# A change to a kernel

A Trainium2 kernel in raw Bass. Each change is traced through the code before it is run; then its result is given, and at the end why.

## The inputs

From the reference program:

~~~python
kernel_name = 'mk_vit_tower_postln_d1_tok_img1024_r4_4dbc27'
~~~

The reference program's inputs, by name, type and shape:

~~~text
x: float32 [8, 3, 256, 256]
L0_tok_scharr: float32 [2, 1, 3, 3]
L0_attn_Wq: float32 [256, 256]
L0_attn_bq: float32 [256]
L0_attn_Wk: float32 [256, 256]
L0_attn_bk: float32 [256]
L0_attn_Wv: float32 [256, 256]
L0_attn_bv: float32 [256]
L0_ffn_Wr: float32 [256, 8]
L0_ffn_W1: float32 [8, 256, 1024]
L0_ffn_W2: float32 [8, 1024, 256]
~~~

## The kernel

This version passes the check below. Parts that the changes do not touch are left out, as marked.

~~~python
from contextlib import ExitStack
import numpy as np
import concourse.bass as bass
from concourse import mybir
P = 128
ALU = mybir.AluOpType
ACT = mybir.ActivationFunctionType
AX_X = mybir.AxisListType.X
F32 = mybir.dt.float32
F32R = mybir.dt.float32r
BF16 = mybir.dt.bfloat16
U32 = mybir.dt.uint32
GRAY = (0.2989, 0.587, 0.114)
EPS = 1e-5
MASKED = -3.0e38
CAP_FACTOR = 1.25
NOWHERE = 1 << 20
def vit_tower_kernel(
    nc: bass.Bass,
    x: bass.AP,
    scharr: bass.AP,
    Wq: bass.AP,
# ... lines 23 to 31 left out
):
    B, CH, S, D = x.shape
    E, _, F = W1.shape
    DC, SC, FC = D // P, S // P, F // P
    T = B * S
    CAP = int(CAP_FACTOR * T / E)
    TAPS = 3
    REACH = P + 2
    SPAN = P + 4
    PAD_COLS = D + TAPS - 1
    ROW = D + 2
    SLOTS = [(i, min(P, CAP - i)) for i in range(0, CAP, P)]
    NS = len(SLOTS)
    SCALE = float(D) ** -0.5
    assert D == 2 * P and S == 2 * P and CH == 3 and F % P == 0
    dispatched = nc.dram_tensor("dispatched", [E * CAP, ROW], F32, kind="Internal").ap()
    out_rows = out.rearrange("b s d -> (b s) d")
    with ExitStack() as ctx:
        def sb(name, shape, dt=F32):
            return ctx.enter_context(nc.sbuf_tensor(name, shape, dt))
        def sem(name):
            return ctx.enter_context(nc.semaphore(name))
        bank = [ctx.enter_context(nc.psum_tensor(f"bank{i}", [P, 512], F32)) for i in range(8)]
        BIAS_OUT = 64
# ... lines 56 to 59 left out
        TAP_COLS = 2 * TAPS * TAPS
# ... lines 61 to 78 left out
        VG, XG, VCOLS = D, D + E, D + 2 * E + 2
        side = sb("side", [P, DC, VCOLS - D])
        const_gate = sb("const_gate", [P, E])
        WCOLS = DC * F + FC * D
        PIECE = WCOLS // 4
# ... lines 84 to 88 left out
        def halves(start, *dims):
            n = int(np.prod(dims))
            names = "abc"[:len(dims)]
            cut = f"p ({' '.join(names)}) -> p {' '.join(names)}"
            sizes = dict(zip(names, dims))
            return [t[:, start:start + n].rearrange(cut, **sizes) for t in (attn_hi, attn_lo)]
# ... lines 95 to 98 left out
        GRAY_AT = 3 * DC * S + DC * (D + VCOLS)
# ... lines 100 to 102 left out
        BAND = TAPS * 2 * SPAN
# ... lines 104 to 106 left out
        PIX, MASK, EIN = 2 * CH * SC * D, TAPS * SPAN, E * NS * ROW
# ... lines 108 to 133 left out
        rstd = sb("rstd", [P, 2, SC])
# ... lines 135 to 139 left out
        TR = 3
# ... lines 141 to 160 left out
        def hidden_halves(n):
            if n >= FC * (E - 1) + 2:
                c = slice((n % FC) * CAP, (n % FC + 1) * CAP)
                return w_hi[:, E % 2, c], w_lo[:, E % 2, c]
            return h_hi[:, n % 3, :], h_lo[:, n % 3, :]
# ... lines 166 to 170 left out
        def pick(b, s):
            return sums[:, s, :] if b == B - 1 else tokens_mem[:, s * CAP:(s + 1) * CAP]
        SUM_BANKS, TURNED, LAST_BANKS = (4, 5), ((2, 0), (2, D), (6, 0)), (3, 7, 4)
# ... lines 174 to 209 left out
        pool_step = sem("pool_step")
# ... lines 211 to 245 left out
        var_ready = sem("var_ready")
        rstd_ready = sem("rstd_ready")
        t_ready = sem("t_ready")
        lone_scale_ready = sem("lone_scale_ready")
        lone_ready = sem("lone_ready")
        lsub_ready = sem("lsub_ready")
# ... lines 252 to 271 left out
        BLANKS = 4
        KB = E * CAP // P // BLANKS
        L = B - 1
        @block.sync
        def _(sp):
            def load_picture(b):
                if b >= 2:
                    sp.wait_ge(gray_ready, b - 1)
                sp.dma_start(pix[:, b % 2].rearrange("p c s d -> p (c s) d"),
                             x[b].rearrange("c (s p) d -> p (c s) d", p=P)).then_inc(pix_in[b % 2], 16)
            def load_first(e):
                if e >= 2:
                    sp.wait_ge(w_lo_ready, 4 * (e - 1))
                sp.dma_start(w_raw[:, e % 2, 0:DC * F].rearrange("p (c f) -> p c f", c=DC),
                             W1[e].rearrange("(c p) f -> p c f", p=P)).then_inc(w_in[e % 2], 16)
            def load_second(e):
                sp.dma_start(w_raw[:, e % 2, DC * F:WCOLS].rearrange("p (c d) -> p c d", c=FC),
                             W2[e].rearrange("(c p) d -> p c d", p=P)).then_inc(w_in[e % 2], 16)
            def store_lone(b):
                sp.wait_ge(lone_ready, b + 1)
                sp.dma_start(out_rows[b * S:(b + 1) * S].rearrange("(s p) d -> p s d", p=P), lone[:, b % 2]
                             ).then_inc(lone_out[b % 2], 16)
            def load_rows(e):
                full = CAP // P
                sp.dma_start(ein[:, e, 0:full, :],
                             dispatched[e * CAP:e * CAP + full * P].rearrange("(j p) r -> p j r", p=P)
                             ).then_inc(ein_in[e], 16)
                sp.dma_start(ein[0:CAP - full * P, e, full, :],
                             dispatched[e * CAP + full * P:(e + 1) * CAP]).then_inc(ein_in[e], 16)
            def fill_table(k):
                sp.dma_start(dispatched_w[:, k * KB:(k + 1) * KB, :],
                             blank[:, :].unsqueeze(1).broadcast_to([P, KB, ROW])).then_inc(blanked, 16)
            sp.dma_start(wq[:, :, :], Wq.rearrange("(p c) d -> p c d", c=DC)).then_inc(attn_w_in, 16)
            sp.dma_start(wk[:, :, :], Wk.rearrange("(p c) d -> p c d", c=DC)).then_inc(attn_w_in, 16)
            sp.dma_start(pix[:, 0, :, 0, :], x[0, :, 0:P, :].rearrange("c p d -> p c d")).then_inc(first_pix, 16)
            sp.dma_start(pix[:, 0, :, 1, :], x[0, :, P:S, :].rearrange("c p d -> p c d")).then_inc(pix_in[0], 16)
            sp.dma_start(wv[:, :, :], Wv.rearrange("(c p) d -> p c d", p=P)).then_inc(wv_in, 16)
            sp.dma_start(wr[:, :, :], Wr.rearrange("(c p) e -> p c e", p=P)).then_inc(wr_in, 16)
            load_picture(1)
            for c in range(DC):
                sp.dma_start(bvc[:, c:c + 1], bv[c * P:(c + 1) * P].rearrange("(p o) -> p o", o=1)
                             ).then_inc(consts_in, 16)
            sp.dma_start(bvb[:, :], bv.rearrange("(o d) -> o d", o=1).broadcast_to([P, D])).then_inc(consts_in, 16)
            load_picture(2)
            load_picture(3)
            sp.wait_ge(pool_const, 2)
            for i in range(B + 2):
                if i < 2:
                    fill_table(2 * i)
                    fill_table(2 * i + 1)
                if i + 4 < B:
                    load_picture(i + 4)
                if 2 <= i < 6:
                    load_first((i - 2) // 2) if i % 2 == 0 else load_second((i - 2) // 2)
                if i >= 2:
                    store_lone(i - 2)
                if i == L:
                    for b in range(L - 1 - TR, L - 1):
                        sp.wait_ge(rows_out[b % TR], 16 * SC * (b // TR + 1))
                    load_rows(0)
            for i in range(TR):
                sp.wait_ge(rows_out[i], 16 * SC * len(range(i, B, TR)))
            for e in (1, 0, *range(2, E)):
                if e == 0:
                    sp.wait_ge(early_turned, 1)
                load_rows(e)
            for e in range(2, E):
                load_first(e)
                load_second(e)
            for i in range(2):
                sp.wait_ge(lone_out[i], 16 * (B // 2))
                sp.wait_ge(z_out[i], 16 * NS * (E // 2))
        @block.gpsimd
        def _(pool):
            steps = [0]
            def step(ins):
                steps[0] += 1
                ins.then_inc(pool_step, 1)
            def settle():
                pool.wait_ge(pool_step, steps[0])
            def link(ins):
                step(ins)
                settle()
            link(pool.memset(tap_mask[:, :, :], 0.0))
            for dy in range(TAPS):
                pool.affine_select(out=tap_mask[:, dy], in_=tap_mask[:, dy],
                                   compare_op=ALU.not_equal, fill=1.0, base=TAPS - dy,
                                   pattern=[[-1, SPAN]], channel_multiplier=1).then_inc(mask_ready, 1)
            for half in (gray_hi, gray_lo):
                step(pool.memset(half[:, :, :, 0:1].bitcast(F32), 0.0))
                step(pool.memset(half[:, :, :, PAD_COLS - 1:PAD_COLS].bitcast(F32), 0.0))
            settle()
            step(pool.memset(avg[:, :], 1.0 / D))
            link(pool.memset(ident[:, :], 0.0))
            pool.affine_select(out=ident[:, :], in_=ident[:, :], compare_op=ALU.not_equal, fill=1.0,
                               base=0, pattern=[[-1, P]], channel_multiplier=1).then_inc(pool_const, 1)
            link(pool.memset(blank[:, :], 0.0))
            pool.memset(blank[:, D + 1:D + 2].bitcast(U32), NOWHERE).then_inc(pool_const, 1)
            step(pool.memset(causal[:, :], 0.0))
            step(pool.memset(tri[:, :], 1.0))
# ... lines 372 to 386 left out
            def scale_rows(b):
                pool.wait_ge(var_ready, b + 1)
                if b >= 2:
                    pool.wait_ge(t_ready, SC * (b - 1))
                    pool.wait_ge(lexp_ready, b - 1)
                link(pool.tensor_tensor(rstd[:, b % 2], ve[:, :], minus_half[:, 0:SC], ALU.pow))
                pool.tensor_tensor(nmr[:, b % 2], nmean[:, :], rstd[:, b % 2], ALU.mult).then_inc(rstd_ready, 1)
            def number_rows(b):
                if b >= TR:
                    pool.wait_ge(rows_out[b % TR], 16 * SC * (b // TR))
                step(pool.tensor_copy(trow[:, b % TR, :, D + 1:D + 2].bitcast(U32),
                                      token_id[:, SC * b:SC * b + SC].unsqueeze(2)))
            def scale_lone(b):
                link(pool.tensor_tensor(v2[:, :], rstd[:, b % 2], rstd[:, b % 2], ALU.mult))
                link(pool.tensor_tensor(v2n[:, :], v2[:, :], mv[:, :, 1], ALU.mult))
                link(pool.tensor_scalar(v2e[:, :], v2n[:, :], 1.0, EPS / 4, ALU.mult, ALU.add))
                if b >= 2:
                    pool.wait_ge(lone_ready, b - 1)
                pool.tensor_tensor(lone_scale[:, b % 2], v2e[:, :], minus_half[:, 0:SC], ALU.pow
                                   ).then_inc(lone_scale_ready, 1)
            def gate_tokens(b):
                pool.wait_ge(rowc_ready, b + 1)
                if b >= 2:
                    pool.wait_ge(onehot_ready, b - 1)
                pool.tensor_tensor(gate_in[:, b % 2], val[:, b % 2, :, XG:XG + E],
                                   const_gate[:, :].unsqueeze(1).broadcast_to([P, SC, E]), ALU.add
                                   ).then_inc(gate_in_ready, 1)
            def tally(b):
                pool.wait_ge(onehot_ready, b + 1)
                if b >= 1:
                    pool.wait_ge(tallied, b)
                link(pool.tensor_tensor(onehots[:, b + 1, :], onehots[:, b, :], onehot[:, b % 2, 0, :], ALU.add))
                pool.tensor_tensor(onehots[:, b + 1, :], onehots[:, b + 1, :], onehot[:, b % 2, 1, :], ALU.add
                                   ).then_inc(tallied, 1)
            def scatter(b):
                pool.wait_ge(slot_ready, b + 1)
                pool.wait_ge(factor_ready, b + 1)
                settle()
                if b == 0:
                    pool.wait_ge(blanked, 16 * BLANKS)
                if b == L - 1:
                    pool.wait_ge(ein_in[0], 32)
                for s in range(SC):
                    pool.indirect_dma_start(
                        dispatched, bass.IndirectOffsetOnAxis(ap=slot[:, b % TR, s:s + 1], axis=0),
                        trow[:, b % TR, s, :], None, bounds_check=E * CAP - 1, oob_is_err=False
                    ).then_inc(rows_out[b % TR], 16)
            def add_blue(b):
                pool.wait_ge(blue_ready, b - 1)
                pool.wait_ge(warm_ready, b - 1)
                pool.tensor_tensor(red[:, b % 2], red[:, b % 2], pix[:, b % 2, 2], ALU.add).then_inc(gray_ready, 1)
            for i in range(B):
                if i >= 1:
                    tally(i - 1)
                if i >= 2:
                    scatter(i - 2)
                gate_tokens(i)
                if i >= 1:
                    number_rows(i - 1)
                    scale_rows(i - 1)
                if i + 2 < B:
                    add_blue(i + 2)
                if i >= 1:
                    scale_lone(i - 1)
            number_rows(L)
            scale_rows(L)
            scatter(L - 1)
            scale_lone(L)
            scatter(L)
            def scale_out(e):
                pool.wait_ge(yvar_ready, e + 1)
                if e >= 2:
                    pool.wait_ge(z_ready, e - 1)
                link(pool.tensor_tensor(yrstd[:, e % 2], yve[:, :], minus_half[:, 0:NS], ALU.pow))
                pool.tensor_tensor(ynmr[:, e % 2], ynmean[:, :], yrstd[:, e % 2], ALU.mult).then_inc(yrstd_ready, 1)
            def scatter_tile(e, j):
                n = SLOTS[j][1]
                pool.indirect_dma_start(
                    out_rows, bass.IndirectOffsetOnAxis(ap=ein[0:n, e, j, D + 1:D + 2].bitcast(U32), axis=0),
                    z[0:n, e % 2, j, :], None, bounds_check=T - 1, oob_is_err=False
                ).then_inc(z_out[e % 2], 16)
            def scatter_out(e):
                if e == 0:
                    for i in range(2):
                        pool.wait_ge(lone_out[i], 16 * (B // 2))
                pool.wait_ge(z_ready, e + 1)
                for j in range(NS):
                    scatter_tile(e, j)
            for e in range(E - 1):
                scale_out(e)
                if e < E - 2:
                    scatter_out(e)
            def scale_last(j):
                e, c = E - 1, slice(j, j + 1)
                pool.wait_ge(yvar_ready, E + j)
                link(pool.tensor_tensor(yrstd[:, e % 2, c], yve[:, c], minus_half[:, c], ALU.pow))
                pool.tensor_tensor(ynmr[:, e % 2, c], ynmean[:, c], yrstd[:, e % 2, c], ALU.mult
                                   ).then_inc(yrstd_ready, 1)
            scale_last(0)
            scatter_out(E - 2)
            for j in range(NS):
                if j + 1 < NS:
# ... lines 489 to 492 left out
        def _(act):
            def scale_blue(b):
                act.wait_ge(pix_in[b % 2], 16 * (b // 2 + 1))
                act.activation(pix[:, b % 2, 2], pix[:, b % 2, 2], ACT.Copy, scale=GRAY[2] / GRAY[0]
                               ).then_inc(blue_ready, 1)
            def gray_high(b):
                act.wait_ge(gray_ready, b + 1)
                if b >= 2:
                    act.wait_ge(conv_done, DC * (b - 1))
                act.activation(gray_hi[:, b % 2, :, 1:D + 1], red[:, b % 2], ACT.Copy).then_inc(gray_hi_ready, 1)
            def band_high():
                act.wait_ge(band_ready, 2)
                act.activation(band_hi[:, :, :, :], band[:, :, :, :], ACT.Copy).then_inc(band_hi_ready, 1)
            def edges(b, c):
                if b >= 1:
                    act.wait_ge(xT_ready, b)
                act.wait_ge(conv_done, DC * b + c + 1)
                act.activation(edges_abs[:, c].rearrange("p f s -> p (f s)"), bank[c][:, :], ACT.Abs
                               ).then_inc(edges_ready, 1)
            def tokens_high(b):
                act.wait_ge(xT_ready, b + 1)
                if b >= 2:
                    act.wait_ge(scores_done, b - 1)
                act.activation(xT_hi[:, b % 2], xT[:, b % 2], ACT.Copy).then_inc(xT_hi_ready, 1)
# ... lines 517 to 524 left out
            def project_values(b):
                act.wait_ge(v_done, b + 1)
                if b >= 2:
                    act.wait_ge(attn_done, b - 1)
                    act.wait_ge(gate_in_ready, b - 1)
                for s in range(SC):
                    act.activation(val[:, b % 2, s, :], bank[s][:, 0:VCOLS - 2], ACT.Copy)
            def row_constant(b):
                if b >= 1:
                    act.wait_ge(nbias_ready, SC * b)
                for s in range(SC):
                    ins = act.activation(rowc[:, s:s + 1], bank[s][:, VCOLS - 2:VCOLS - 1], ACT.Identity,
                                         bias=bias_dot[:, 0:1], scale=SCALE)
                ins.then_inc(rowc_ready, 1)
            def probs(b):
                if b >= 1:
                    act.wait_ge(pT_done, b)
                for s in range(SC):
                    n = (s + 1) * P
                    act.wait_ge(nbias_ready, SC * b + s + 1)
                    ins = act.activation(prob[:, s, 0:n], score[:, s, 0:n], ACT.Exp, bias=nbias[:, s:s + 1],
                                         scale=-1.0, accum_out=psumr[:, b % 2, s:s + 1])
                ins.then_inc(probs_ready, 1)
            def prob_t(b):
                act.wait_ge(pT_done, b + 1)
                if b >= 1:
                    act.wait_ge(attn_done, b)
                act.activation(probT[:, :], bank[7][:, 0:S + P], ACT.Copy).then_inc(probT_ready, 1)
            def norm_rows(b):
                act.wait_ge(rstd_ready, b + 1)
                if b >= TR:
                    act.wait_ge(rows_out[b % TR], 16 * SC * (b // TR))
                for s in range(SC):
                    act.activation(trow[:, b % TR, s, 0:D], resid[:, b % 2, s, :], ACT.Identity,
                                   bias=nmr[:, b % 2, s:s + 1], scale=rstd[:, b % 2, s:s + 1]).then_inc(t_ready, 1)
            def norm_lone(b):
                act.wait_ge(lone_scale_ready, b + 1)
                act.wait_ge(t_ready, SC * (b + 1))
                if b >= 2:
                    act.wait_ge(lone_out[b % 2], 16 * (b // 2))
                for s in range(SC):
                    ins = act.activation(lone[:, b % 2, s, :], trow[:, b % TR, s, 0:D], ACT.Copy,
                                         scale=lone_scale[:, b % 2, s:s + 1])
                ins.then_inc(lone_ready, 1)
            def route_exp(b):
                act.wait_ge(lsub_ready, b + 1)
                if b >= 1:
                    act.wait_ge(factor_ready, b)
                for s in range(SC):
                    ins = act.activation(lexp[:, s, :], lsub[:, s, :], ACT.Exp, scale=rstd[:, b % 2, s:s + 1],
                                         accum_out=lsum[:, s:s + 1])
                ins.then_inc(lexp_ready, 1)
            def split_high(n):
                e, k = divmod(n, 4)
                c = slice(k * PIECE, (k + 1) * PIECE)
                act.wait_ge(w_in[e % 2], 32 * (e // 2 + 1))
                if e >= 2:
                    act.wait_ge(h_used, FC * (e - 1))
                act.activation(w_hi[:, e % 2, c], w_raw[:, e % 2, c], ACT.Copy).then_inc(w_hi_ready, 1)
            act.dma_start(taps[:, :], bass.AP(scharr.tensor, 0, [[0, 1], [1, TAP_COLS]])).then_inc(taps_in, 16)
            act.dma_start(bqc[:, :], bq.rearrange("(p c) -> p c", c=DC)).then_inc(bias_in, 16)
            act.dma_start(bkc[:, :], bk.rearrange("(p c) -> p c", c=DC)).then_inc(bias_in, 16)
            act.wait_ge(scaled_ready, 1)
            act.wait_ge(mask_ready, 1)
            for dx in range(TAPS):
                for f in range(2):
                    tap = f * TAPS * TAPS + dx
                    ins = act.activation(band[:, dx, f, :], tap_mask[:, 0], ACT.Copy, scale=half_taps[:, tap:tap + 1])
                ins.then_inc(part_ready, 1)
            band_high()
            gray_high(0)
            act.wait_ge(setup_mm, 3)
            for c in range(DC):
                ins = act.activation(wvT_hi[:, c, 0:D], bank[2][:, c * D:(c + 1) * D], ACT.Copy)
            ins.then_inc(wv_hi_ready, 1)
            for c in range(DC):
                edges(0, c)
            gray_high(1)
            tokens_high(0)
            act.wait_ge(setup_ev, 1)
            for i in range(B):
                if 1 <= i < L:
                    gray_high(i + 1)
                project_keys(i)
                project_values(i)
                row_constant(i)
                if i + 2 < B:
                    scale_blue(i + 2)
                else:
                    split_high(i + 2 - B)
                if i >= 2:
                    norm_lone(i - 2)
                probs(i)
                prob_t(i)
                if i < L:
                    edges(i + 1, 0)
                if i >= 1:
                    norm_rows(i - 1)
                if i < L:
                    edges(i + 1, 1)
                if i >= 1:
                    route_exp(i - 1)
                if i < L:
                    tokens_high(i + 1)
            norm_lone(L - 1)
            norm_rows(L)
            route_exp(L)
            norm_lone(L)
            split_high(2)
            def ein_t(e):
                if e >= 2:
                    act.wait_ge(h_done, FC * (e - 1))
                for c, b in enumerate((3, 7) if e else (0, 1)):
                    act.wait_ge(einT_done, DC * e + c + 1)
                    act.activation(einT_hi[:, e % 2, c, :], bank[b][:, 0:CAP], ACT.Copy).then_inc(einT_hi_ready, 1)
            def hidden(e, j):
                n = FC * e + j
                act.wait_ge(h_done, n + 1)
                if n >= 3:
                    act.wait_ge(h_used, min(n - 2, FC * (E - 1)))
                act.activation(hidden_halves(n)[0], bank[n % 2][:, 0:CAP], ACT.Relu).then_inc(h_hi_ready, 1)
            def store_sums(e):
                if e >= 1:
                    act.wait_ge(turned, e)
                for c in range(DC):
                    if c < DC - 1:
                        act.wait_ge(chunk_done, (DC - 1) * e + c + 1)
                    else:
                        act.wait_ge(h_used, FC * (e + 1))
                    act.activation(sums[:, c, :], bank[SUM_BANKS[c]][:, 0:CAP], ACT.Copy).then_inc(sum_ready, 1)
            def norm_out(e):
                act.wait_ge(yrstd_ready, e + 1)
                if e >= 2:
                    act.wait_ge(z_out[e % 2], 16 * NS * (e // 2))
                for j, (_, n) in enumerate(SLOTS):
                    ins = act.activation(z[0:n, e % 2, j, :], y[0:n, e % 2, j, :], ACT.Identity,
                                         bias=ynmr[0:n, e % 2, j:j + 1], scale=yrstd[0:n, e % 2, j:j + 1])
                ins.then_inc(z_ready, 1)
            ein_t(0)
            for e in range(E):
                for j in range(FC):
                    hidden(e, j)
                    if j == 0:
                        split_high(4 * e + 3)
                    if e >= 1 and j == 1:
                        store_sums(e - 1)
                    if e >= 2 and j == 2:
                        norm_out(e - 2)
                    if e == E - 1 and j == 7:
                        norm_out(e - 1)
                    if e + 1 < E:
                        if j in (3, 4, 7):
                            split_high(4 * (e + 1) + (3, 4, 7).index(j))
                        if j == 5:
                            ein_t(e + 1)
            e = E - 1
            act.wait_ge(z_out[e % 2], 16 * NS * (e // 2))
            for j, (_, n) in enumerate(SLOTS):
                act.wait_ge(yrstd_ready, E + j)
                act.activation(z[0:n, e % 2, j, :], y[0:n, e % 2, j, :], ACT.Identity,
                               bias=ynmr[0:n, e % 2, j:j + 1], scale=yrstd[0:n, e % 2, j:j + 1]
                               ).then_inc(z_ready, 1)
        @block.vector
        def _(dve):
            steps = [0]
            def step(ins):
                steps[0] += 1
                ins.then_inc(dve_step, 1)
            def settle():
                dve.wait_ge(dve_step, steps[0])
            def link(ins):
                step(ins)
                settle()
            def make_gray(b):
                dve.wait_ge(pix_in[b % 2], 16 * (b // 2 + 1))
                link(dve.scalar_tensor_tensor(red[:, b % 2], pix[:, b % 2, 1], GRAY[1] / GRAY[0], pix[:, b % 2, 0],
                                              ALU.mult, ALU.add))
                dve.scalar_tensor_tensor(red[:, b % 2], pix[:, b % 2, 2], GRAY[2] / GRAY[0], red[:, b % 2],
                                         ALU.mult, ALU.add).then_inc(gray_ready, 1)
            def red_and_green(b):
                dve.wait_ge(pix_in[b % 2], 16 * (b // 2 + 1))
                dve.scalar_tensor_tensor(red[:, b % 2], pix[:, b % 2, 1], GRAY[1] / GRAY[0], pix[:, b % 2, 0],
                                         ALU.mult, ALU.add).then_inc(warm_ready, 1)
            def gray_low(b):
                dve.wait_ge(gray_hi_ready, b + 1)
                dve.tensor_tensor(gray_lo[:, b % 2, :, 1:D + 1], red[:, b % 2],
                                  gray_hi[:, b % 2, :, 1:D + 1].bitcast(F32), ALU.subtract).then_inc(gray_lo_ready, 1)
# ... lines 712 to 747 left out
            def tokens(b):
                dve.wait_ge(edges_ready, DC * (b + 1))
                if b >= 2:
                    dve.wait_ge(scores_done, b - 1)
                dve.tensor_tensor(xT[:, b % 2], edges_abs[:, :, 0, :], edges_abs[:, :, 1, :], ALU.add
                                  ).then_inc(xT_ready, 1)
            def tokens_low(b):
                dve.wait_ge(xT_hi_ready, b + 1)
                dve.tensor_tensor(xT_lo[:, b % 2], xT[:, b % 2], xT_hi[:, b % 2].bitcast(F32), ALU.subtract
                                  ).then_inc(xT_lo_ready, 1)
            def split_low(n):
                e, k = divmod(n, 4)
                c = slice(k * PIECE, (k + 1) * PIECE)
                dve.wait_ge(w_hi_ready, n + 1)
                dve.tensor_tensor(w_lo[:, e % 2, c], w_raw[:, e % 2, c], w_hi[:, e % 2, c].bitcast(F32),
                                  ALU.subtract).then_inc(w_lo_ready, 1)
            def residual_in(b, s):
                if s == 0:
                    dve.wait_ge(xnat_done, b + 1)
                if b == 0 and s == 0:
                    dve.wait_ge(consts_in, 48)
                ins = dve.tensor_tensor(xb[:, b % 2, s, :], bank[2][:, s * D:(s + 1) * D], bvb[:, :], ALU.add)
                step(ins) if s < SC - 1 else ins.then_inc(xb_ready, 1)
# ... lines 771 to 793 left out
            def softmax_sum(b):
                dve.wait_ge(probs_ready, b + 1)
                step(dve.reciprocal(rinv[:, b % 2, :], psumr[:, b % 2, :]))
            def residual(b):
                dve.wait_ge(attn_done, b + 1)
                settle()
                dve.wait_ge(xb_ready, b + 1)
                if b >= 2:
                    dve.wait_ge(t_ready, SC * (b - 1))
                for s, at in enumerate((7, 5)):
                    dve.scalar_tensor_tensor(resid[:, b % 2, s, :], bank[at][:, 0:D],
                                             rinv[:, b % 2, s:s + 1], xb[:, b % 2, s, :], ALU.mult, ALU.add
                                             ).then_inc(resid_ready, 1)
            def moments(b):
                for s in range(SC):
                    dve.wait_ge(resid_ready, SC * b + s + 1)
                    step(dve.bn_stats(stats[:, s, :], resid[:, b % 2, s, :]))
                if b >= 1:
                    dve.wait_ge(lone_scale_ready, b)
                settle()
                for s in range(SC):
                    step(dve.bn_aggr(mv[:, s, :], stats[:, s, :]))
                settle()
                step(dve.tensor_scalar(nmean[:, :], mv[:, :, 0], -1.0, None, ALU.mult))
                dve.tensor_scalar(ve[:, :], mv[:, :, 1], EPS, None, ALU.add).then_inc(var_ready, 1)
            def route(b):
                dve.wait_ge(attn_done, b + 1)
                dve.wait_ge(gate_in_ready, b + 1)
                settle()
                for s, at in enumerate((7, 5)):
                    step(dve.scalar_tensor_tensor(gate[:, s, :], bank[at][:, VG:VG + E], rinv[:, b % 2, s:s + 1],
                                                  gate_in[:, b % 2, s, :], ALU.mult, ALU.add))
                settle()
                link(dve.tensor_reduce(lmax[:, :], gate[:, :, :], AX_X, ALU.max))
                peak = lmax[:, :].unsqueeze(2).broadcast_to([P, SC, E])
                step(dve.tensor_tensor(hit[:, :, :], gate[:, :, :], peak, ALU.is_equal))
                if b >= 1:
                    dve.wait_ge(lexp_ready, b)
                dve.tensor_tensor(lsub[:, :, :], gate[:, :, :], peak, ALU.subtract).then_inc(lsub_ready, 1)
                settle()
                link(dve.tensor_tensor(hrank[:, :, :], hit[:, :, :], rank[:, :, :], ALU.mult))
                if b >= 2:
                    dve.wait_ge(tallied, b - 1)
                link(dve.tensor_reduce(best[:, b % 2], hrank[:, :, :], AX_X, ALU.max))
                dve.tensor_tensor(onehot[:, b % 2], rank[:, :, :],
                                  best[:, b % 2].unsqueeze(2).broadcast_to([P, SC, E]), ALU.is_equal
                                  ).then_inc(onehot_ready, 1)
            def factor(b):
                dve.wait_ge(lexp_ready, b + 1)
                dve.reciprocal(trow[:, b % TR, :, D], lsum[:, :]).then_inc(factor_ready, 1)
            def assign(b):
                dve.wait_ge(count_done, b + 1)
                dve.wait_ge(onehot_ready, b + 1)
                count = bank[4][:, 0:SC * E].rearrange("p (s e) -> p s e", e=E)
                step(dve.tensor_tensor(mine[:, :, :], onehot[:, b % 2], count, ALU.mult))
                step(dve.tensor_scalar(base[:, :], best[:, b % 2], -float(CAP), float(E * CAP - 1),
                                       ALU.mult, ALU.add))
                settle()
                link(dve.tensor_reduce(place[:, :], mine[:, :, :], AX_X, ALU.add))
                step(dve.tensor_scalar(over[:, :], place[:, :], float(CAP), float(NOWHERE), ALU.is_gt, ALU.mult))
                step(dve.tensor_tensor(basep[:, :], base[:, :], place[:, :], ALU.add))
                settle()
                if b >= TR:
                    dve.wait_ge(rows_out[b % TR], 16 * SC * (b // TR))
                if b >= L - 1:
                    link(dve.tensor_tensor(placed[:, :], basep[:, :], over[:, :], ALU.add))
                    for s in range(SC):
                        dve.tensor_scalar(pick(b, s), slot_index, placed[:, s:s + 1], None, ALU.is_equal
                                          ).then_inc(pick_ready, 1)
                dve.tensor_tensor(slot[:, b % TR, :], basep[:, :], over[:, :], ALU.add).then_inc(slot_ready, 1)
# ... lines 864 to 887 left out
            step(dve.tensor_copy(const_gate[:, :], bank[5][:, BIAS_OUT + DC * E:BIAS_OUT + DC * E + E]))
            dve.wait_ge(wr_centred, 1)
            settle()
            link(dve.tensor_copy(wvT_hi[:, :, D:VCOLS], side[:, :, :]))
            dve.tensor_tensor(wvT_lo[:, :, D:VCOLS], side[:, :, :], wvT_hi[:, :, D:VCOLS].bitcast(F32),
                              ALU.subtract).then_inc(setup_ev, 1)
            dve.wait_ge(pool_const, 3)
            for i in range(B):
                if i >= 1:
                    route(i - 1)
                if 1 <= i < L:
                    gray_low(i + 1)
                if i >= 2:
                    factor(i - 2)
                keys_low(i)
                if i >= 1:
                    residual(i - 1)
                softmax_max(i)
                if i >= 1:
                    moments(i - 1)
                residual_in(i, 0)
                residual_in(i, 1)
                if i >= 1:
                    assign(i - 1)
                softmax_sum(i)
                if i + 2 < B:
                    red_and_green(i + 2)
                elif i < L:
                    split_low(0)
                if i < L:
                    tokens(i + 1)
                    tokens_low(i + 1)
            residual(L)
            route(L)
            moments(L)
            factor(L - 1)
            assign(L)
            factor(L)
            split_low(1)
            def ein_t(e):
                for c, b in enumerate((3, 7) if e else (0, 1)):
                    dve.wait_ge(einT_hi_ready, DC * e + c + 1)
                    ins = dve.tensor_tensor(einT_lo[:, e % 2, c, :], bank[b][:, 0:CAP],
                                            einT_hi[:, e % 2, c, :].bitcast(F32), ALU.subtract)
                    ins.then_inc(einT_ready, 1)
            def hidden(e, j):
                n = FC * e + j
                dve.wait_ge(h_hi_ready, n + 1)
                hi, lo = hidden_halves(n)
                dve.scalar_tensor_tensor(lo, bank[n % 2][:, 0:CAP], 0.0, hi.bitcast(F32), ALU.max, ALU.subtract
                                         ).then_inc(h_ready, 1)
            def expert_out(e):
                if e >= 2:
                    dve.wait_ge(z_ready, e - 1)
                dve.wait_ge(turned, e + 1)
                if e == 0:
                    dve.wait_ge(ein_in[0], 64)
                for j, (_, n) in enumerate(SLOTS):
                    at, o = TURNED[j]
                    dve.scalar_tensor_tensor(y[0:n, e % 2, j, :], bank[at][0:n, o:o + D],
                                             ein[0:n, e, j, D:D + 1], ein[0:n, e, j, 0:D],
                                             ALU.mult, ALU.add).then_inc(y_ready, 1)
            def expert_stats(e):
                for j, (_, n) in enumerate(SLOTS):
                    dve.wait_ge(y_ready, NS * e + j + 1)
                    step(dve.bn_stats(ystats[0:n, j, :], y[0:n, e % 2, j, :]))
            def expert_var(e):
                if e >= 1:
                    dve.wait_ge(yrstd_ready, e)
                settle()
                for j, (_, n) in enumerate(SLOTS):
                    step(dve.bn_aggr(ymv[0:n, j, :], ystats[0:n, j, :]))
                settle()
                step(dve.tensor_scalar(ynmean[:, :], ymv[:, :, 0], -1.0, None, ALU.mult))
                settle()
                dve.tensor_scalar(yve[:, :], ymv[:, :, 1], EPS, None, ALU.add).then_inc(yvar_ready, 1)
            ein_t(0)
            for e in range(E):
                for j in range(FC):
                    hidden(e, j)
                    if j in (0, 1):
                        split_low(4 * e + 2 + j)
                    if e >= 1:
                        if j == 3:
                            expert_out(e - 1)
                        if j == (7 if e < E - 1 else 4):
                            expert_stats(e - 1)
                        if j == (7 if e < E - 1 else 5):
                            expert_var(e - 1)
                    if e + 1 < E:
                        if j in (4, 6):
                            split_low(4 * (e + 1) + (j - 4) // 2)
                        if j == 5:
                            ein_t(e + 1)
            e = E - 1
            dve.wait_ge(yrstd_ready, e)
            for j, (_, n) in enumerate(SLOTS):
                dve.wait_ge(last_done, j + 1)
                dve.scalar_tensor_tensor(y[0:n, e % 2, j, :], bank[LAST_BANKS[j]][0:n, 0:D],
                                         ein[0:n, e, j, D:D + 1], ein[0:n, e, j, 0:D],
                                         ALU.mult, ALU.add).then_inc(y_ready, 1)
                dve.wait_ge(y_ready, NS * e + j + 1)
                link(dve.bn_stats(ystats[0:n, j, :], y[0:n, e % 2, j, :]))
                link(dve.bn_aggr(ymv[0:n, j, :], ystats[0:n, j, :]))
                step(dve.tensor_scalar(ynmean[:, j:j + 1], ymv[:, j, 0:1], -1.0, None, ALU.mult))
                dve.tensor_scalar(yve[:, j:j + 1], ymv[:, j, 1:2], EPS, None, ALU.add).then_inc(yvar_ready, 1)
                settle()
        @block.tensor
        def _(pe):
            def product(to, a, b, first, last):
                (ah, al), (bh, bl) = a, b
                pe.matmul(to, ah, bh, start=first, stop=False)
                pe.matmul(to, ah, bl, start=False, stop=False)
                return pe.matmul(to, al, bh, start=False, stop=last)
            def setup_keys():
                pe.wait_ge(attn_w_in, 16 * 2)
                for c in range(DC):
                    for k in range(DC):
                        ins = pe.matmul(bank[3][:, c * D:(c + 1) * D], wq[:, k, c * P:(c + 1) * P],
                                        wk[:, k, :], start=(k == 0), stop=(k == DC - 1))
                ins.then_inc(setup_mm, 1)
# ... lines 1009 to 1048 left out
            def convolve(b, c, terms=range(3)):
                if 0 in terms:
                    pe.wait_ge(gray_hi_ready, b + 1)
                    if b >= 1:
                        pe.wait_ge(rowc_ready, b)
                acc = bank[c][:, :].rearrange("p (f s) -> p f s", f=2)
                halves = (gray_hi, band_hi), (gray_lo, band_hi), (gray_hi, band_lo)
                for t in terms:
                    half, of_band = halves[t]
                    if c == 0 and t == 1:
                        pe.wait_ge(gray_lo_ready, b + 1)
                    for dx in range(TAPS):
                        if b == 0 and c == 0 and dx == 0 and t != 1:
                            pe.wait_ge(band_hi_ready if t == 0 else band_lo_ready, 1)
                        for s in range(SC):
                            first, last = t == dx == s == 0, t == dx == TAPS - 1 and s == SC - 1
                            ins = pe.matmul(acc[:, :, s * (S - REACH):s * (S - REACH) + REACH],
                                            half[:, b % 2, s, c * P + dx:c * P + dx + P],
                                            of_band[:, dx, :, 2 - 2 * s:2 - 2 * s + REACH],
                                            start=first, stop=last, skip_group_check=True)
                if 2 in terms:
                    ins.then_inc(conv_done, 1)
            def project_keys(b):
# ... lines 1072 to 1074 left out
                for t, (half, of_x) in enumerate(((wqk_hi, xT_hi), (wqk_lo, xT_hi), (wqk_hi, xT_lo))):
                    if t == 2:
                        pe.wait_ge(xT_lo_ready, b + 1)
                    for c in range(DC):
                        for k in range(DC):
                            ins = pe.matmul(bank[3][:, c * S:(c + 1) * S], half[:, k, c * P:(c + 1) * P],
                                            of_x[:, b % 2, k, :], start=(t == c == k == 0),
                                            stop=(t == 2 and k == DC - 1), skip_group_check=True)
                ins.then_inc(y_done, 1)
            def tokens_as_rows(b):
                pe.wait_ge(xT_ready, b + 1)
                if b >= 1:
                    pe.wait_ge(xb_ready, b)
                for s in range(SC):
                    for c in range(DC):
                        ins = pe.transpose(bank[2][:, s * D + c * P:s * D + (c + 1) * P],
                                           xT[:, b % 2, c, s * P:(s + 1) * P], ident[:, :])
                ins.then_inc(xnat_done, 1)
# ... lines 1093 to 1102 left out
            def scores(b):
# ... lines 1104 to 1106 left out
                for t, (half, of_x) in enumerate(((yT_hi, xT_hi), (yT_hi, xT_lo), (yT_lo, xT_hi))):
                    if t == 2:
                        pe.wait_ge(yT_ready, b + 1)
                    for s in range(SC):
                        n = (s + 1) * P
                        for k in range(DC):
                            ins = pe.matmul(bank[6][:, s * S:s * S + n], half[:, k, s * P:(s + 1) * P],
                                            of_x[:, b % 2, k, 0:n], start=(t == s == k == 0),
                                            stop=(t == 2 and k == DC - 1), skip_group_check=True)
                ins.then_inc(scores_done, 1)
            def prob_t(b):
                pe.wait_ge(probs_ready, b + 1)
                if b >= 1:
                    pe.wait_ge(resid_ready, SC * b)
                    pe.wait_ge(onehot_ready, b)
                pe.transpose(bank[7][:, 0:P], prob[:, 0, 0:P], ident[:, :])
                pe.transpose(bank[7][:, P:2 * P], prob[:, 1, 0:P], ident[:, :])
                pe.transpose(bank[7][:, 2 * P:3 * P], prob[:, 1, P:2 * P], ident[:, :]).then_inc(pT_done, 1)
            def attend(b):
                pe.wait_ge(probT_ready, b + 1)
                pe.matmul(bank[7][:, 0:XG], probT[:, 0:P], val[:, b % 2, 0, 0:XG], start=True, stop=True)
                pe.matmul(bank[5][:, 0:XG], probT[:, P:2 * P], val[:, b % 2, 0, 0:XG], start=True, stop=False)
                pe.matmul(bank[5][:, 0:XG], probT[:, 2 * P:3 * P], val[:, b % 2, 1, 0:XG], start=False, stop=True
                          ).then_inc(attn_done, 1)
            def count(b):
                pe.wait_ge(onehot_ready, b + 1)
                if b >= 1:
                    pe.wait_ge(tallied, b)
                    pe.wait_ge(slot_ready, b)
                o, acc = 0, bank[4]
                pe.matmul(acc[:, o:o + E], ones[:, :], onehots[:, b, :], start=True, stop=False)
                pe.matmul(acc[:, o:o + E], tri[:, :], onehot[:, b % 2, 0, :], start=False, stop=True)
                pe.matmul(acc[:, o + E:o + 2 * E], ones[:, :], onehots[:, b, :], start=True, stop=False)
                pe.matmul(acc[:, o + E:o + 2 * E], ones[:, :], onehot[:, b % 2, 0, :], start=False, stop=False)
                pe.matmul(acc[:, o + E:o + 2 * E], tri[:, :], onehot[:, b % 2, 1, :], start=False, stop=True
                          ).then_inc(count_done, 1)
            def keep_warm(n):
                for _ in range(n):
                    pe.matmul(bank[3][:, :], xT_hi[:, 0, 0, 0:P], xT_hi[:, 0].rearrange("p c s -> p (c s)"),
                              start=True, stop=True)
            pe.wait_ge(row_ready, 1)
            pe.wait_ge(taps_in, 16)
            pe.matmul(bank[4][:, 0:TAP_COLS], one_row[:, :], taps[:, :], start=True, stop=True).then_inc(taps_spread, 1)
            pe.wait_ge(still_ready, 1)
            keep_warm(10)
            setup_keys()
            setup_biases()
            setup_values()
            for c in range(DC):
                convolve(0, c)
            setup_gate()
            pe.wait_ge(setup_ev, 1)
            tokens_as_rows(0)
            for i in range(B):
                project_keys(i)
                project_values(i)
                scores(i)
                if i >= 1:
                    count(i - 1)
                if i < L:
                    convolve(i + 1, 0)
                    convolve(i + 1, 1, (0, 1))
                    prob_t(i)
                    convolve(i + 1, 1, (2,))
                    attend(i)
                    tokens_as_rows(i + 1)
            keep_warm(5)
            prob_t(L)
            attend(L)
            def place(b):
                if b == L - 1:
                    pe.wait_ge(rowc_ready, B)
                for c in range(DC):
                    for s in range(SC):
                        pe.wait_ge(pick_ready, SC * (b - L + 1) + s + 1)
                        pe.wait_ge(t_ready, SC * b + s + 1)
                        ins = pe.matmul(bank[c][:, 0:CAP], trow[:, b % TR, s, c * P:(c + 1) * P], pick(b, s),
                                        start=(b == L - 1 and s == 0), stop=(b == L and s == SC - 1),
                                        skip_group_check=True)
                    if b == L:
                        ins.then_inc(einT_done, 1)
            def early_turn():
                pe.wait_ge(ein_in[0], 32)
                for c in range(DC):
                    for j, (o, n) in enumerate(SLOTS):
                        ins = pe.matmul(bank[c][:, o:o + n], ein[0:n, 0, j, c * P:(c + 1) * P], ident[0:n, 0:n],
                                        start=False, stop=False, skip_group_check=True)
                ins.then_inc(early_turned, 1)
            place(L - 1)
            count(L)
            early_turn()
            place(L)
            def ein_t(e):
                pe.wait_ge(ein_in[e], 32)
                pe.wait_ge(einT_ready, DC * e)
                for c, b in enumerate((3, 7)):
                    for j, (o, n) in enumerate(SLOTS):
                        ins = pe.transpose(bank[b][:, o:o + n], ein[0:n, e, j, c * P:(c + 1) * P],
                                           ident[0:n, 0:n])
                    ins.then_inc(einT_done, 1)
            def hidden(e, j):
                n = FC * e + j
                if j == 0:
                    pe.wait_ge(w_lo_ready, 4 * e + 2)
                if n >= 2:
                    pe.wait_ge(h_ready, n - 1)
                for k in range(DC):
                    if j == 0:
                        pe.wait_ge(einT_ready, DC * e + k + 1)
                    w = slice(k * F + j * P, k * F + (j + 1) * P)
                    ins = product(bank[n % 2][:, 0:CAP], (w_hi[:, e % 2, w], w_lo[:, e % 2, w]),
                                  (einT_hi[:, e % 2, k, :], einT_lo[:, e % 2, k, :]), k == 0, k == DC - 1)
                ins.then_inc(h_done, 1)
            def wait_hidden(e, j):
                pe.wait_ge(h_ready, FC * e + j + 1)
                if j % 4 == 0:
                    pe.wait_ge(w_lo_ready, 4 * e + 3 + j // 4)
            def halves_of_hidden(n, cols):
                return [half[:, cols] for half in hidden_halves(n)]
            def halves_of_second(e, first, end):
                return w_hi[:, e % 2, first:end], w_lo[:, e % 2, first:end]
            def expert_out(e, j):
                n = FC * e + j
                wait_hidden(e, j)
                w = DC * F + j * D
                for c in range(DC):
                    if j == 0 and e >= 1:
                        pe.wait_ge(sum_ready, DC * (e - 1) + c + 1)
                    ins = product(bank[SUM_BANKS[c]][:, 0:CAP], halves_of_second(e, w + c * P, w + (c + 1) * P),
                                  halves_of_hidden(n, slice(0, CAP)), j == 0, j == FC - 1)
                    if j == FC - 1 and c < DC - 1:
                        ins.then_inc(chunk_done, 1)
                ins.then_inc(h_used, 1)
# ... lines 1240 to 1249 left out
            def last_tile(i, j):
                o, m = SLOTS[i]
                w = DC * F + j * D
                ins = product(bank[LAST_BANKS[i]][0:m, 0:D], halves_of_hidden(FC * (E - 1) + j, slice(o, o + m)),
                              halves_of_second(E - 1, w, w + D), j == 0, j == FC - 1)
                if j == FC - 1:
                    ins.then_inc(last_done, 1)
            for e in range(E):
                for j in range(FC):
                    hidden(e, j)
                    if j == 5 and e + 1 < E:
                        ein_t(e + 1)
                    n = FC * e + j - 2
# ... lines 1263 to 1265 left out
                    elif n >= 0:
                        expert_out(n // FC, n % FC)
                    if j == 2 and e >= 1:
                        turn_out(e - 1)
            for j in range(FC - 2, FC):
# ... lines 1271 to 1276 left out
_INS = ['x', 'L0_tok_scharr', 'L0_attn_Wq', 'L0_attn_bq', 'L0_attn_Wk', 'L0_attn_bk', 'L0_attn_Wv', 'L0_attn_bv',
        'L0_ffn_Wr', 'L0_ffn_W1', 'L0_ffn_W2']
_OUTS = [((8, 256, 256), 'float32')]
def kernel(**inputs):
# ... lines 1281 to 1286 left out
    for name in _INS:
        a = _np.ascontiguousarray(inputs[name])
        arrays[f"in_{name}_dram"] = a
        args.append(nc.dram_tensor(f"in_{name}_dram", a.shape, _mybir.dt.from_np(a.dtype), kind="ExternalInput").ap())
    for i, (shape, dtype) in enumerate(_OUTS):
        dt = _mybir.dt.from_np(_np.dtype(dtype))
        args.append(nc.dram_tensor(f"out_{i}_dram", shape, dt, kind="ExternalOutput").ap())
# ... lines 1294 to 1298 left out
~~~

## The check

Each version is built for the chip and then run in the instruction-level simulator with its race detector on. The run must end, and the outputs must be finite and agree with the reference within bounds. A version can fail by a data race, a semaphore race, a deadlock, NaN or inf, wrong values, a read of memory that it has not written, or a refusal by the build. The simulator fills memory that was never written with NaN and refuses most reads of bytes that still belong to an earlier tile.

## Change 1, to the kernel above

~~~diff
--- before.py
+++ after.py
@@ -323,7 +323,7 @@
                     load_picture(i + 4)
                 if 2 <= i < 6:
                     load_first((i - 2) // 2) if i % 2 == 0 else load_second((i - 2) // 2)
-                if i >= 2:
+                if 2 <= i < B + 1:
                     store_lone(i - 2)
                 if i == L:
                     for b in range(L - 1 - TR, L - 1):
@@ -335,6 +335,7 @@
                 if e == 0:
                     sp.wait_ge(early_turned, 1)
                 load_rows(e)
+            store_lone(L)
             for e in range(2, E):
                 load_first(e)
                 load_second(e)
@@ -420,6 +421,7 @@
                                    ).then_inc(tallied, 1)
             def scatter(b):
                 pool.wait_ge(slot_ready, b + 1)
+                pool.wait_ge(t_ready, SC * (b + 1))
                 pool.wait_ge(factor_ready, b + 1)
                 settle()
                 if b == 0:
@@ -451,8 +453,8 @@
             number_rows(L)
             scale_rows(L)
             scatter(L - 1)
+            scatter(L)
             scale_lone(L)
-            scatter(L)
             def scale_out(e):
                 pool.wait_ge(yvar_ready, e + 1)
                 if e >= 2:
@@ -612,25 +614,25 @@
                     scale_blue(i + 2)
                 else:
                     split_high(i + 2 - B)
-                if i >= 2:
+                if 2 <= i < L:
                     norm_lone(i - 2)
                 probs(i)
-                prob_t(i)
                 if i < L:
                     edges(i + 1, 0)
-                if i >= 1:
-                    norm_rows(i - 1)
+                prob_t(i)
                 if i < L:
                     edges(i + 1, 1)
                 if i >= 1:
                     route_exp(i - 1)
                 if i < L:
                     tokens_high(i + 1)
+                if i >= 1:
+                    norm_rows(i - 1)
+            norm_lone(L - 2)
             norm_lone(L - 1)
+            split_high(2)
             norm_rows(L)
             route_exp(L)
-            norm_lone(L)
-            split_high(2)
             def ein_t(e):
                 if e >= 2:
                     act.wait_ge(h_done, FC * (e - 1))
@@ -666,6 +668,8 @@
                     hidden(e, j)
                     if j == 0:
                         split_high(4 * e + 3)
+                    if e == 0 and j == 1:
+                        norm_lone(L)
                     if e >= 1 and j == 1:
                         store_sums(e - 1)
                     if e >= 2 and j == 2:
@@ -918,12 +922,13 @@
                     tokens(i + 1)
                     tokens_low(i + 1)
             residual(L)
+            factor(L - 1)
             route(L)
             moments(L)
-            factor(L - 1)
             assign(L)
+            split_low(1)
             factor(L)
-            split_low(1)
+            split_low(2)
             def ein_t(e):
                 for c, b in enumerate((3, 7) if e else (0, 1)):
                     dve.wait_ge(einT_hi_ready, DC * e + c + 1)
@@ -965,7 +970,7 @@
             for e in range(E):
                 for j in range(FC):
                     hidden(e, j)
-                    if j in (0, 1):
+                    if j in (0, 1) and 4 * e + j > 0:
                         split_low(4 * e + 2 + j)
                     if e >= 1:
                         if j == 3:
@@ -1170,8 +1175,9 @@
                     convolve(i + 1, 1, (2,))
                     attend(i)
                     tokens_as_rows(i + 1)
-            keep_warm(5)
+            keep_warm(7)
             prob_t(L)
+            keep_warm(2)
             attend(L)
             def place(b):
                 if b == L - 1:
@@ -1195,7 +1201,9 @@
             place(L - 1)
             count(L)
             early_turn()
+            keep_warm(3)
             place(L)
+            keep_warm(4)
             def ein_t(e):
                 pe.wait_ge(ein_in[e], 32)
                 pe.wait_ge(einT_ready, DC * e)
~~~

### Trace

1. Hunks in order.
- SP: `store_lone` runs in the loop for b = 0..6, and `store_lone(L)` moves behind the `load_rows` calls. Touches `lone`, `lone_ready`, `lone_out`.
- Pool `scatter`: new wait `t_ready >= SC * (b + 1)`.
- Pool tail: `scatter(L)` now precedes `scale_lone(L)`.
- Act loop: `norm_lone` runs only for i = 2..6; `edges(i + 1, 0)` goes before `prob_t(i)`; `norm_rows(i - 1)` moves behind `route_exp(i - 1)` and `tokens_high(i + 1)`. Touches `trow`, `resid`, `rstd`, `nmr`, `lexp`, `lsum`, banks 0, 1 and 7.
- Act tail: `norm_lone(5)`, `norm_lone(6)`, `split_high(2)`, `norm_rows(7)`, `route_exp(7)`; `norm_lone(7)` goes into expert 0, j = 1.
- Vector tail: `factor(6)` goes before `route(7)`; `split_low(1)` before `factor(7)`; `split_low(2)` after it and skipped at e = 0, j = 0.
- PE: warming matmuls 5 to 7, plus 2, 3 and 4 more, on bank 3, reading `xT_hi[:, 0]`.

2. SP. The loop has i = 0..9, so `2 <= i < 9` stores b = 0..6, and the late call stores b = 7. `lone_out[1]` still totals 4 stores, 64. Can SP hang on `lone_ready >= 8`? That increment comes from `norm_lone(7)` after Act's `hidden(0, 1)`, which needs `h_done >= 2`. PE needs `w_lo_ready >= 2` and `einT_ready`, and the weights of expert 0 were loaded at i = 2, 3. `load_first(2)` and later loads are not needed for that. No cycle there.

3. Scatter. `scatter(0)` at Pool i = 2 waits `t_ready >= 2`, given by `norm_rows(0)` at the end of Act i = 1. That needs `rstd_ready >= 1` from Pool i = 1. In the middle, `scatter(3)` at i = 5 waits 8, from Act i = 4. Last, `scatter(7)` waits 16, from `norm_rows(7)`, whose `rstd_ready >= 8` comes from `scale_rows(7)`, ahead of both scatters in Pool's queue. The new wait replaces the order that `factor_ready` used to carry while `norm_rows(b)` stood before `route_exp(b)`. The trow columns 0..D are covered by it.

4. Pool tail. Does anyone need `lone_scale_ready >= 8` before `scatter(7)` can run? `moments(7)` waits `lone_scale_ready >= 7`, given by `scale_lone(6)` in Pool i = 7. Only `norm_lone(7)` waits for 8. `mv` is not rewritten after `moments(7)`. This closes.

5. Act, reuse of `trow`. `norm_rows(6)` writes slot 0, last read by `norm_lone(3)` at i = 5. `norm_rows(7)` writes slot 1, last read by `norm_lone(4)` at i = 6. The delayed `norm_lone(5)` reads slot 2, which no later block takes. `scale_lone(7)` waits `lone_ready >= 6`, given by `norm_lone(5)`. No overwrite.

6. Act, `route_exp` before `norm_rows`. The instruction is `act.activation(lexp[:, s, :], lsub[:, s, :], ACT.Exp, scale=rstd[:, b % 2, s:s + 1], ...)`. Its waits are `lsub_ready >= b + 1` and, for b >= 1, `factor_ready >= b`. Neither is `rstd_ready`. The wait `act.wait_ge(rstd_ready, b + 1)` is the first line of `norm_rows(b)`, which formerly stood ahead in Act's queue. Who orders Pool's write of `rstd[:, b % 2]` before this read now?

7. First trip, Act i = 1, `route_exp(0)`. The writer is `link(pool.tensor_tensor(rstd[:, b % 2], ve[:, :], minus_half[:, 0:SC], ALU.pow))` in `scale_rows(0)`, after `var_ready >= 1`. That comes from the end of `moments(0)`. The vector order at i = 1 is `route(0)`, `gray_low(2)`, `keys_low(1)`, `residual(0)`, `softmax_max(1)`, `moments(0)`. `lsub_ready` becomes 1 inside `route(0)`, ahead of `moments(0)`. It says nothing about `rstd`.

8. Could another wait ahead of it in Act i = 1 imply the write?
- `norm_lone` does not run at i = 1.
- `probs(1)` waits `nbias_ready >= 3` and `>= 4`; the scores for block 1 are handled by `softmax_max(1)`, queued before `moments(0)`. Its body is left out, but it cannot follow `var_ready >= 1` in completion by queue position.
- `edges(2, 0)` waits `xT_ready >= 2`, from `tokens(1)` at vector i = 0, and `conv_done >= 5`.
- `prob_t(1)` waits `pT_done >= 2`; PE `prob_t(1)` waits `probs_ready >= 2`, `resid_ready >= 2`, `onehot_ready >= 1`. `resid_ready` is incremented by `residual(0)`, again before `moments(0)`.
- `edges(2, 1)` waits `conv_done >= 6`. PE's `convolve(2, ...)` waits `gray_hi_ready >= 3`, `gray_lo_ready >= 3`, `rowc_ready >= 2`. `gray_hi_ready` rests on `gray_ready >= 3`, from `add_blue(2)`, at Pool i = 0.
None reaches `scale_rows(0)`, at Pool i = 1.

9. Left-out bodies: `project_keys` on Act, `project_keys`, `project_values` and `scores` on PE, and `keys_low` and `softmax_max` on the vector engine, are wholly or partly unseen. The latter two are queued before `moments(0)`, so they could not wait for its result without hanging. PE's block 1 scores feed that softmax and are under the same restriction. `tokens(2)`, behind `moments(0)` in the vector queue, is awaited only in `tokens_high(2)`, after `route_exp(0)`.

10. Middle trip, i = 4, b = 3: `norm_lone(2)` waits `lone_scale_ready >= 3`, reached in Pool i = 3 after `scale_rows(2)`. The read needs `scale_rows(3)`, Pool i = 4. `factor_ready >= 3` is `factor(2)` at vector i = 4, before `moments(3)`. The hole stays. At b = 6 (i = 7) it is the same. Only `route_exp(7)` in the tail still follows `norm_rows(7)` and is covered. The Trainium skill's architecture overview says engines run in parallel and synchronize only through semaphores, so timing does not order the read. At b = 0 a fast Act could even meet unwritten `rstd`; a long wait through PE makes that unlikely.

11. Reverse direction: `scale_rows(b)` waits both `t_ready` and `lexp_ready` for b - 2, so the overwrite side is guarded. `residual(b)` waits `t_ready`, guarding `resid`.

12. Vector tail. `factor(6)` waits `lexp_ready >= 7`, from Act i = 7, which needs `factor(5)` from vector i = 7. `split_low(1)` waits `w_hi_ready >= 2`, satisfied at Act i = 7; `split_low(2)` waits 3, from `split_high(2)`, queued before `norm_rows(7)`. The loop condition `4 * e + j > 0` drops only n = 2, so each piece is made once, in order. No hang.

13. Warming matmuls write bank 3, whose next printed user is `ein_t(1)` on the same engine, which overwrites. They read `xT_hi` slot 0, last written for block 6. Whether `xT_hi` shares bytes with later buffers is in unprinted declarations and stays open.

14. Weighing. The trace finds no cycle and the queues drain. The fault that every schedule carries is the missing order between Pool's `pow` into `rstd` and Act's `route_exp(b)` for b = 0..6, first met at b = 0. With likely timing the values may even be right, but the race detector should report it. NaN or an unwritten read is the lesser possibility.

Verdict before the run: it fails with a data race (chance of passing: 4 in 100).

### Result

The version failed with a data race.

~~~text
RaceCondition: Single-core race (core 0)
READ(rstd) without proper synchronization with prior op WRITE(rstd) which is Pool instruction #36, but this READ is only synchronized with Pool instructions through #31.
Prior Instruction I-201 :  PL TensorTensor wait:S[var_ready]>=1 out=[dt.float32@rstd_set:[[4, 128], [1, 2]]] in=[dt.float32@ve_set:[[2, 128], [1, 2]], dt.float32@minus_half_set:[[4, 128], [1, 2]]] op=AluOpType.pow  update:S[pool_step]++1
Current Instruction I-675 : ACT Activation wait:S[lsub_ready]>=1 out=[dt.float32@lexp_set:[[16, 128], [1, 8]], dt.float32@lsum_set:[[2, 128], [1, 1]]] in=[dt.float32@lsub_set:[[16, 128], [1, 8]], 0, dt.float32@rstd_set:[[4, 128], [1, 1]], 0] func=ActivationFunctionType.Exp 
~~~

## Trying a fix

Step 6 found it. The current instruction, Act's `Exp`, waits only `lsub_ready>=1` and knows Pool through #31; the prior `pow` writing `rstd` is Pool #36. A repair can give `route_exp(b)` its own `rstd_ready` wait, which covers every block and keeps `norm_rows` late.

~~~diff
--- before.py
+++ after.py
@@ -571,4 +571,5 @@
             def route_exp(b):
                 act.wait_ge(lsub_ready, b + 1)
+                act.wait_ge(rstd_ready, b + 1)
                 if b >= 1:
                     act.wait_ge(factor_ready, b)
~~~

`rstd_ready` rises only after the `pow` has settled, so the read is ordered for every b. `scale_rows(b)` needs `moments(b)`, which needs no later `lexp_ready` than b, so no cycle forms. `factor(b)` no longer inherits the `rows_out` wait of `norm_rows(b)`, but `assign(b)` already waits there on the vector engine. The main risk is shared bytes in unprinted declarations, under the added warming reads of `xT_hi` or the earlier weight splits. Chance of passing: 83 in 100.

The patched version passed the check.

The run confirms that the added wait orders the `rstd` read for the check's run; the patched version was not run on a chip. The patch cures the fault. `norm_rows` stays last, but `route_exp` and the `tokens_high` behind it again wait for `scale_rows`, as they did before the change. No further place needs mending in the printed code. The other hunks were tested only together.

## Why change 1 failed

Engines are ordered only through semaphores, as the Trainium skill's architecture overview says. Before the change, `norm_rows(b)` stood ahead in ScalarE's queue and its first wait covered the `scale` operand. A chip has the same missing order: a read that comes early takes an old or unwritten scale into `lexp` and `lsum`, and so into the factor in `trow`. How often that would happen is not run.

The trace in hindsight. The verdict before the run was right. Steps 6 and 7 decided it, and the message confirms the pair at b = 0.

Step 9 is false where it says `tokens(2)` is "awaited only in `tokens_high(2)`". PE's `tokens_as_rows(2)` and ScalarE's `edges(3, 0)` also wait `xT_ready >= 3`. Neither precedes `route_exp(0)` on ScalarE, so the finding stands.

Step 3 gives the new wait one column too many. `t_ready` covers columns 0 to D - 1 of `trow`; column D is written by `factor(b)` and is covered by `factor_ready`. Both waits stand in `scatter`, so its result stands.

Step 9 also reasons about left-out bodies by queue position; the message bears out its result. Step 13 left open whether `xT_hi` shares bytes with later buffers. The patched version keeps the added warming matmuls and passes, which shows only that the simulator reports no fault in their reads; it does not settle whether bytes are shared.

To carry over. When calls are reordered on one engine's queue, list the waits inside the call that moves later, and check for each call now ahead of it whether its operands, a per-partition scale included, relied on one of those waits. Check too whether another engine took the signal of a call now ahead as proof that the moved call had run, as `scatter` did through `factor_ready` before it got its own `t_ready` wait.
